# A change to a kernel

A Trainium2 kernel in Tile. Each change is traced through the code before it is run; then its result is given, and at the end why.

## The inputs

From the reference program:

~~~python
kernel_name = 'mk_adj_resnorm_d4_adj_256_1f9602'
~~~

The reference program's inputs, by name, type and shape:

~~~text
x: float32 [4096, 256]
adj: float32 [4096, 4096]
L0_gnn_W: float32 [512, 256]
L0_gnn_b: float32 [256]
L1_gnn_W1: float32 [64, 256]
L1_gnn_W2: float32 [64, 64]
L1_gnn_W3: float32 [64, 256]
L1_gnn_U1: float32 [2, 256, 256]
L1_gnn_U2: float32 [2, 256, 256]
L1_gnn_ln_g: float32 [256]
L1_gnn_ln_b: float32 [256]
L2_gnn_weight: float32 [513, 256]
L2_gnn_bias: float32 [256]
L3_gnn_W: float32 [256, 256]
L3_gnn_b: float32 [256]
~~~

## The kernel

This version passes the check below. Parts that the changes do not touch are left out, as marked.

~~~python
import math
from contextlib import ExitStack
import numpy as np
import concourse.bass as bass
import concourse.tile as tile
from concourse import mybir
from concourse.masks import make_identity
from concourse._compat import with_exitstack
F32 = mybir.dt.float32
I32 = mybir.dt.int32
U8 = mybir.dt.uint8
F8 = mybir.dt.float8e4
U16 = mybir.dt.uint16
BF16 = mybir.dt.bfloat16
F32R = mybir.dt.float32r
AF = mybir.ActivationFunctionType
ALU = mybir.AluOpType
AX = mybir.AxisListType
PSUM = bass.MemoryType.PSUM
DRAM = bass.MemoryType.DRAM
P = 128
D = 256
DA = 64
STEPS = 2
TOP_P = 0.9
LN_EPS = 1e-5
UPPER = -4096
BITS_HI = 0x3F800001
ALL_BITS = 30
NG = 16
PROBES = 5
LATER = (1, 4)
KEPT = 16
MATCHES_LATER = 3
MATCHES = 1
PAD = 8 * MATCHES_LATER
AIM = 0.65
TINY = 1e-18
PER_ONE = 7.0
SLOTS_IN = 9
@with_exitstack
def gnn_stack(ctx, tc, x, adjt, adjn, w0, b0, w1, w2t, w3t, u1t, u2t, ln_g, ln_b, w2, b2, w3, b3, out):
    nc = tc.nc
    N = x.shape[0]
    NT = N // P
    LC = min(512, N)
    NLC = N // LC
    JP = min(8, NT)
    NJP = NT // JP
    J0 = min(4, NT)
    BITS_LO = int(np.array(0.09 / N, np.float32).view(np.int32))
    const = ctx.enter_context(tc.tile_pool(name="const", bufs=1))
    xpool = ctx.enter_context(tc.tile_pool(name="xpool", bufs=1))
    hpool = ctx.enter_context(tc.tile_pool(name="hpool", bufs=1))
    work = ctx.enter_context(tc.tile_pool(name="work", bufs=2))
    dram = ctx.enter_context(tc.tile_pool(name="dram", bufs=1, space=DRAM))
    ps_two = ctx.enter_context(tc.tile_pool(name="ps_two", bufs=1, space=PSUM))
    ps_acc = ctx.enter_context(tc.tile_pool(name="ps_acc", bufs=1, space=PSUM))
    ps_tr = ctx.enter_context(tc.tile_pool(name="ps_tr", bufs=2, space=PSUM))
    ps_lg = ctx.enter_context(tc.tile_pool(name="ps_lg", bufs=2, space=PSUM))
    mm_bank = ps_two.tile([P, 2, D], F32, name="mm_bank")
    acc_bank = ps_two.tile([P, 2, D], F32, name="acc_bank")
    turns = {"mm": 0, "acc": 0}
    def half(bank):
        turns[bank] ^= 1
        return (mm_bank if bank == "mm" else acc_bank)[:, turns[bank], :]
    def load_bcast(pool, src, name):
        t = pool.tile([P, src.shape[0]], F32, name=name)
        nc.scalar.dma_start(t, src[None, :].to_broadcast([P, src.shape[0]]))
        return t
    keys = ExitStack()
    kS = keys.enter_context(tc.tile_pool(name="keys", bufs=1)).tile([P, N], F32R, name="kS")
    ident = const.tile([P, P], F32, name="ident")
    make_identity(nc, ident)
    ones_col = const.tile([P, 1], F32, name="ones_col")
    nc.vector.memset(ones_col, 1.0)
    mhalf = const.tile([P, 1], F32, name="mhalf")
    nc.vector.memset(mhalf, -0.5)
    rs = const.tile([P, NT], F32, name="rs")
    dinv = const.tile([P, NT], F32, name="dinv")
    nef = const.tile([P, NT], F32, name="nef")
    wq_sb = const.tile([P, 2, 2 * DA], F32, name="wq_sb")
    w3t_sb = const.tile([P, 2, 2 * DA], F32, name="w3t_sb")
    x1_d = dram.tile([N, D], F32, name="x1_d")
    x1b_d = dram.tile([N, D], F32, name="x1b_d")
    x2_d = dram.tile([N + P, D], F32, name="x2_d")
    x3_d = dram.tile([N, D], F32, name="x3_d")
    zu_d = dram.tile([N + P, 2 * D], F32, name="zu_d")
    xa_d = dram.tile([N + P, D], F32, name="xa_d")
    xf_d = dram.tile([N, D], F32, name="xf_d")
    list_d = [dram.tile([N + P, 1], I32, name=f"list{n}_d") for n in range(STEPS)]
    adj8_d = [dram.tile([P, NT, P], F8, name=f"adj8_{it}_d") for it in range(NT)]
    h_d = dram.tile([N + P, D], F32, name="h_d")
    k_d = dram.tile([N + P, P], F32, name="k_d")
    blank = const.tile([P, NT], I32, name="blank")
    nc.gpsimd.iota(blank, pattern=[[1, NT]], base=0, channel_multiplier=NT)
    nc.vector.tensor_scalar(blank, blank, P - 1, None, op0=ALU.bitwise_and)
    nc.vector.tensor_scalar(blank, blank, float(N), None, op0=ALU.add)
    def rows(t, it):
        return t[it * P : (it + 1) * P, :]
    def all_rows(t):
        return t.rearrange("(t p) d -> p t d", p=P)
    def load_w(pool, src, name):
        t = pool.tile([P, src.shape[0] // P, src.shape[1]], F32, name=name)
        nc.scalar.dma_start(t, src.rearrange("(c p) o -> p c o", p=P))
        return t
    def adj_piece(pool, src, it, c, tag, jp=JP, bufs=4):
        t = pool.tile([P, jp, P], F32R, tag=tag, name=f"{tag}_{it}_{c}", bufs=bufs)
        nc.gpsimd.dma_start(t, src[it, :, c * jp : (c + 1) * jp, :])
        return t
    def split(up, dst, src, copy=nc.scalar.copy):
        nc.vector.tensor_scalar(up, src.bitcast(I32), UPPER, None, op0=ALU.bitwise_and)
        copy(dst[:, :, :D], up.bitcast(F32))
        nc.vector.tensor_sub(dst[:, :, D:], src, up.bitcast(F32))
    def load_halves(scratch, src, queue, cols=slice(None), ahead=2, copy=nc.scalar.copy):
        xh = hpool.tile([P, NT, 2 * D], F32R, tag="H", name="xh")
        W = J0 * D
        for c in range(NT // J0):
            s = slice(c * J0, (c + 1) * J0)
            t, up = (scratch[:, k * W : (k + 1) * W].rearrange("p (j d) -> p j d", d=D) for k in (c % ahead, ahead + c % 2))
            if queue is None:
                t = src[:, s, :]
            else:
                queue.dma_start(t, all_rows(src)[:, s, cols])
            split(up.bitcast(I32), xh[:, s, :], t, copy)
        return xh
    def adj_matmul(pool, acc, it, halves, piece, each=None):
        for c in range(NJP):
            a = piece(it, c)
            for j in range(JP):
                jt = c * JP + j
                nc.tensor.matmul(acc, a[:, j, :], halves(jt), start=(jt == 0), stop=(jt == NT - 1))
            if each is not None:
                each(c, a)
    def transposed(*srcs):
        n = 2 * len(srcs)
        ps = ps_tr.tile([P, 4, P], F32, tag="tr", name="tr")
        for s, src in enumerate(srcs):
            for c in range(2):
                nc.tensor.transpose(ps[:, 2 * s + c, :], src[:, c * P : (c + 1) * P], ident)
        t = work.tile([P, 4, P], F32, tag="xt", name="xt")
        nc.scalar.copy(t[:, :n, :], ps[:, :n, :])
        return t
    def ln_stats(t):
        st = work.tile([P, 6], F32, tag="bn6", name="bn6")
        nc.vector.bn_stats(st, t)
        mv = work.tile([P, 2], F32, tag="bn2", name="bn2")
        nc.vector.bn_aggr(mv, st)
        ve = work.tile([P, 1], F32, tag="ve", name="ve")
        nc.vector.tensor_scalar(ve, mv[:, 1:2], LN_EPS, None, op0=ALU.add)
        r = work.tile([P, 1], F32, tag="rstd", name="rstd")
        nc.gpsimd.tensor_tensor(r, ve, mhalf, op=ALU.pow)
        return mv, r
    def ln_apply(dst, t, stats):
        mv, r = stats
        nc.vector.tensor_scalar(dst, t, mv[:, 0:1], r, op0=ALU.subtract, op1=ALU.mult)
    def upper(ps):
        up = work.tile([P, P], I32, tag="upk", name="upk", bufs=1)
        nc.vector.tensor_scalar(up, ps.bitcast(I32), UPPER, None, op0=ALU.bitwise_and)
        return up.bitcast(F32)
    def make_keys(xt, dst):
        ps = ps_lg.tile([P, 512], F32, tag="lg", name="k_ps")
        for c in range(2):
            nc.tensor.matmul(ps[:, :P], w3t_sb[:, c, :], xt[:, c, :], start=(c == 0), stop=(c == 1))
        up = upper(ps[:, :P])
        nc.scalar.copy(dst[:DA, :], up[:DA, :])
        nc.vector.tensor_sub(dst[DA:, :], ps[DA:, :P], up[DA:, :])
    with tc.tile_pool(name="l0", bufs=1) as l0, tc.tile_pool(name="l0w", bufs=2) as l0w:
        w1_sb = l0.tile([DA, D], F32, name="w1_sb")
        nc.scalar.dma_start(w1_sb, w1)
        w2t_sb = l0.tile([DA, DA], F32, name="w2t_sb")
        nc.scalar.dma_start(w2t_sb, w2t)
        w0_sb = l0.tile([P, 2, 2 * D], F32, name="w0_sb")
# ... lines 174 to 177 left out
        for c in range(NT // J0):
            t = l0.tile([P, J0, D], F32, tag="in", name="x_in", bufs=SLOTS_IN)
            nc.sync.dma_start(t, all_rows(x)[:, c * J0 : (c + 1) * J0, :])
            x_in.append(t)
        lb_sb = load_bcast(l0, ln_b, "lb_sb")
        b0_sb = load_bcast(l0, b0, "b0_sb")
        for c in range(2):
            ps = half("mm")
            nc.tensor.matmul(ps[:, :DA], w1_sb[:, c * P : (c + 1) * P], w2t_sb, start=True, stop=True)
            for h in range(2):
                nc.scalar.copy(wq_sb[:, c, h * DA : (h + 1) * DA], ps[:, :DA])
        for h in range(2):
            nc.scalar.dma_start(w3t_sb[:, :, h * DA : (h + 1) * DA], w3t.rearrange("(c p) o -> p c o", p=P))
        for t in list_d:
            nc.sync.dma_start(t[:N, :].rearrange("(p k) o -> p (k o)", k=NT), blank)
        x1 = xpool.tile([P, NT, D], F32, tag="X", name="x1")
        y0h = hpool.tile([P, NT, 2 * D], F32R, tag="H", name="y0h")
        deg1 = l0.tile([P, NT], F32, name="deg1")
        ones_bf = l0.tile([P, 1], BF16, name="ones_bf")
        nc.vector.memset(ones_bf, 1.0)
        def l0_weights(it, xt):
            ps = ps_acc.tile([P, 512], F32, tag=("acc", "nef")[it % 2], name="xw_ps")
            for c in range(2):
                nc.tensor.matmul(ps, xt[:, c, :], w0_sb[:, c, :], start=(c == 0), stop=(c == 1))
            up = l0w.tile([P, D], I32, tag="up", name="up")
            nc.vector.tensor_scalar(up, ps[:, :D].bitcast(I32), UPPER, None, op0=ALU.bitwise_and)
            nc.scalar.copy(y0h[:, it, :D], up.bitcast(F32))
            nc.vector.tensor_sub(y0h[:, it, D:], ps[:, :D], up.bitcast(F32))
            nc.vector.tensor_add(x1[:, it, :], ps[:, D:], b0_sb)
        turned = None
        for it in range(NT):
            xt = transposed(x_in[it // J0][:, it % J0, :])
            if turned is not None:
                l0_weights(it - 1, turned)
            turned = xt
        l0_weights(NT - 1, turned)
        def l0_main(it):
            acc = ps_acc.tile([P, 512], F32, tag=("acc", "nef")[it % 2], name="acc")
            a8 = l0.tile([P, NT, P], F8, tag="in", name="a8", bufs=SLOTS_IN)
            for s in (slice(0, NT // 2), slice(NT // 2, NT)):
                nc.gpsimd.dma_start(a8[:, s, :], adjt[it, :, s, :])
                nc.sync.dma_start(adj8_d[it][:, s, :], a8[:, s, :])
            def piece(it, c):
                a = l0w.tile([P, JP, P], F32R, tag="adjt", name="a", bufs=4)
                nc.scalar.copy(a, a8[:, c * JP : (c + 1) * JP, :])
                return a
            adj_matmul(l0w, acc, it, lambda jt: y0h[:, jt, :], piece)
            return acc, column_counts(a8)
        def column_counts(a8):
            pairs = a8.bitcast(U16).rearrange("p j i -> p (j i)")
            W = NT * P // 4
            s = l0w.tile([P, W], U16, tag="sums", name="sums", bufs=1)
            nc.vector.tensor_add(s, pairs[:, :W], pairs[:, W:])
            W //= 2
            nc.vector.tensor_add(s[:, :W], s[:, :W], s[:, W : 2 * W])
            words = s[:, :W].bitcast(I32)
            nc.vector.tensor_scalar(words, words, 3, None, op0=ALU.logical_shift_right)
            while W > P // 2:
                W //= 2
                nc.vector.tensor_add(s[:, :W], s[:, :W], s[:, W : 2 * W])
            counts = l0w.tile([P, P], BF16, tag="counts", name="counts")
            nc.vector.tensor_copy(counts, s[:, :W].bitcast(U8))
            return counts
        def l0_degrees(it, counts):
            pd = half("acc")
            nc.tensor.matmul(pd[:, 0:1], counts, ones_bf, start=True, stop=True)
            deg = l0w.tile([P, 1], I32, tag="deg", name="deg")
            nc.vector.tensor_scalar(deg, pd[:, 0:1], 1.0 / PER_ONE, None, op0=ALU.mult)
            rd = work.tile([P, 1], F32, tag="rdeg", name="rdeg")
            nc.vector.tensor_scalar(rd, deg, 1.0, None, op0=ALU.max)
            nc.vector.reciprocal(rd, rd)
            d1 = deg1[:, it : it + 1]
            nc.vector.tensor_scalar(d1, deg, 1.0, None, op0=ALU.add)
            nc.vector.reciprocal(rs[:, it : it + 1], d1)
            return rd
        def l0_agg(it, acc, rd):
            t = l0w.tile([P, D], F32, tag="agg", name="agg")
            nc.vector.scalar_tensor_tensor(t, acc[:, :D], rd, x1[:, it, :], op0=ALU.mult, op1=ALU.add)
            nc.vector.scalar_tensor_tensor(t, acc[:, D:], rd, t, op0=ALU.mult, op1=ALU.add)
            return t
        def l0_end(it, t):
            xi = l0w.tile([P, D], F32, tag="x0i", name="x0i")
            nc.scalar.dma_start(xi, rows(x, it))
            nc.vector.scalar_tensor_tensor(t, t, 0.0, xi, op0=ALU.max, op1=ALU.add)
            ln_apply(x1[:, it, :], t, ln_stats(t))
            x1b = l0w.tile([P, D], F32, tag="x1b", name="x1b")
            nc.vector.tensor_add(x1b, x1[:, it, :], lb_sb)
            nc.sync.dma_start(rows(x1_d, it), x1[:, it, :])
            nc.sync.dma_start(rows(x1b_d, it), x1b)
        def l0_keys(it):
            make_keys(transposed(x1[:, it, :]), kS[:, it * P : (it + 1) * P])
        acc = None
        for it in range(NT + 1):
            if it >= 1:
                agg = l0_agg(it - 1, acc, l0_degrees(it - 1, counts))
            if it < NT:
                acc, counts = l0_main(it)
            if it >= 3:
                l0_keys(it - 3)
            if it >= 1:
                l0_end(it - 1, agg)
        nc.gpsimd.tensor_tensor(dinv, deg1, mhalf.to_broadcast([P, NT]), op=ALU.pow)
        l0_keys(NT - 2)
        l0_keys(NT - 1)
    with tc.tile_pool(name="l1", bufs=1, reuse_waits="tile") as l1:
        cur = {"late": False, "n": 0, "nef_done": False}
        FIRST = [[range(k * NT // 16, (k + 1) * NT // 16) for k in range(2)]]
        FIRST.append([range(5 * NT // 32, 8 * NT // 32), range(8 * NT // 32, 11 * NT // 32)])
        ones_sq = l1.tile([P, P], F32, name="ones_sq")
        nc.vector.memset(ones_sq, 1.0)
        before = l1.tile([P, P], F32, name="before")
        nc.gpsimd.affine_select(before, ones_sq, pattern=[[1, P]], compare_op=ALU.is_gt, fill=0.0, base=0,
                                channel_multiplier=-1)
        ident_r = l1.tile([P, P], F32R, name="ident_r")
        nc.vector.tensor_copy(ident_r, ident)
        upto = l1.tile([P, PAD], F32, name="upto")
        nc.gpsimd.iota(upto, pattern=[[1, PAD]], base=0, channel_multiplier=0, allow_small_or_imprecise_dtypes=True)
        spare = l1.tile([P, 1], F32, name="spare")
        nc.gpsimd.iota(spare, pattern=[[0, 1]], base=N, channel_multiplier=1, allow_small_or_imprecise_dtypes=True)
        spare0 = l1.tile([P, 1], F32, name="spare0")
        nc.vector.memset(spare0, 0.0)
        ids = l1.tile([P, NT], I32, name="ids")
        nc.gpsimd.iota(ids, pattern=[[P, NT]], base=0, channel_multiplier=1)
        slots_of = [l1.tile([P, NT], I32, name=f"slots{n}") for n in range(STEPS)]
        def load_u(n):
            for name, src in (("u1", u1t), ("u2", u2t)):
                t = l1.tile([P, 2, D], F32, tag=name, name=name)
                nc.scalar.dma_start(t, src[n].rearrange("(c p) o -> p c o", p=P))
                cur[name] = t
        def query(xi, xt=None):
            if xt is None:
                xt = transposed(xi)
            ps = half("mm")
            for c in range(2):
                nc.tensor.matmul(ps[:, :P], wq_sb[:, c, :], xt[:, c, :], start=(c == 0), stop=(c == 1))
            up = upper(ps[:, :P])
            q = [work.tile([P, P], F32R, tag=f"q{k}", name=f"q{k}", bufs=3) for k in range(2)]
            nc.scalar.copy(q[0], up)
            nc.vector.tensor_sub(q[1], ps[:, :P], up)
            return q
        def first_queries(src):
            qs = []
            for i in range(2):
                t = work.tile([P, D], F32, tag="h", name="xq")
                nc.sync.dma_start(t, rows(src, i))
                qs.append(query(t))
            return qs
        def logits_chunk(l, q, c):
            s = slice(c * LC, (c + 1) * LC)
            pl = ps_lg.tile([P, 512], F32, tag="lg", name="lg")
            for k in range(2):
                nc.tensor.matmul(pl[:, :LC], q[k], kS[:, s], start=(k == 0), stop=(k == 1))
            nc.scalar.copy(l[:, s], pl[:, :LC])
        def logits_in(l):
            nc.vector.memset(l[:, N:], -1.0)
            return l
        def small(tag, w=1, dt=F32, bufs=2):
            if cur["late"]:
                return cur["lw"].tile([P, w], dt, tag=tag, name=f"{tag}_l", bufs=2 if w == 1 else 1)
            return work.tile([P, w], dt, tag=tag, name=tag, bufs=bufs)
        GW = max(N // NG, 8)
        ngr = N // GW
        def groups(src, dst, ngr=ngr):
            for g in range(ngr):
                nc.vector.max(dst[:, 8 * g : 8 * g + 8], src[:, g * GW : (g + 1) * GW])
        NQ = 4
        QW = N // NQ
        spare_row = l1.tile([P, 4 * QW], U8, name="spare_row")
        no_e = spare_row[:, 4 * P : 4 * P + QW]
        def sparse(st):
            return cur["n"] == 0 and st["tile"] is not None
# ... lines 349 to 361 left out
        def peak_groups(st):
            st["cand"] = cand = small("cand", 8 * ngr, bufs=1)
            groups(st["e"], cand)
            st["m"] = m = small("m")
            nc.vector.tensor_reduce(m, cand, axis=AX.X, op=ALU.max)
            nc.vector.tensor_scalar(m, m, -1.0, None, op0=ALU.mult)
            st["base"] = None
        def peak(st):
            st["m"] = m = small("m")
            nc.vector.tensor_reduce(m, st["e"][:, :N], axis=AX.X, op=ALU.max)
            nc.vector.tensor_scalar(m, m, -1.0, None, op0=ALU.mult)
# ... lines 373 to 412 left out
        def tops(st, rounds):
            cand = st["cand"]
            W = 8 * rounds
# ... lines 416 to 426 left out
        def pick(st, rounds):
            top, thr, base = st["top"], st["thr"], st["base"]
            W = 8 * rounds
# ... lines 430 to 462 left out
        def whole(st, kept):
            nc.vector.tensor_scalar(kept, kept, 1e-12, None, op0=ALU.max)
            st["sc"] = sc = small("sc")
            nc.vector.reciprocal(sc, kept)
        def flag(st):
            pb = half("mm")
            later = st.get("later")
            if later is None:
                nc.tensor.matmul(pb[:1, 0:1], st["bad"], ones_col, start=True, stop=True)
                st["nb"] = small("nbad", 1, I32)[:1, :]
                nc.scalar.copy(st["nb"], pb[:1, :1])
                return
            nc.tensor.matmul(pb[:, 0:1], ones_sq, st["bad"], start=True, stop=True)
            nc.tensor.matmul(pb[:, 1:2], before, st["bad"], start=True, stop=True)
            sofar, slot = small("sofar"), small("slot")
            nc.vector.tensor_add(sofar, later["base"], pb[:, 0:1])
            i = st["tile"]
            at, rows_i = slots_of[cur["n"]][:, i : i + 1], ids[:, i : i + 1]
            nc.vector.scalar_tensor_tensor(slot, pb[:, 1:2], later["base"], spare, op0=ALU.add, op1=ALU.subtract)
            nc.vector.scalar_tensor_tensor(at, slot, st["bad"], spare, op0=ALU.mult, op1=ALU.add)
            later["base"] = sofar
            if i == NT - 1 and cur["n"] == 0:
                st["to"] = to = small("to_last", 1, I32, 1)
                nc.vector.scalar_tensor_tensor(to, st["bad"], float(P), rows_i, op0=ALU.mult, op1=ALU.add)
            nc.gpsimd.indirect_dma_start(
                out=list_d[cur["n"]], out_offset=bass.IndirectOffsetOnAxis(ap=at, axis=0), in_=rows_i, in_offset=None)
        def bit_by_bit(st):
# ... lines 490 to 515 left out
        def settle(st, loop=False):
# ... lines 517 to 523 left out
            M = 8 * (MATCHES if st["base"] is None else MATCHES_LATER)
# ... lines 525 to 533 left out
            for c in range(NQ):
                q = slice(c * QW, (c + 1) * QW)
                nc.vector.scalar_tensor_tensor(e[:, q], e[:, q], t, e[:, q], op0=ALU.is_ge, op1=ALU.mult,
                                               accum_out=kq[:, c : c + 1])
            kept = small("kept")
            nc.vector.tensor_reduce(kept, kq, axis=AX.X, op=ALU.add)
            whole(st, kept)
        def gather(st, k):
            st["G"][k] = g = cur["w"].tile([P, D], F32, tag="G", name="G", bufs=8)
            nc.gpsimd.indirect_dma_start(
                out=g, out_offset=None, in_=x1_d, in_offset=bass.IndirectOffsetOnAxis(ap=st["at"][:, k : k + 1], axis=0))
        GP = LC // P
        def neighbours(n, i, g, acc_r, pn, xf):
            if g % 2 == 0:
                cur["a8"] = cur["w"].tile([P, 2 * GP, P], F8, tag="adj8", name="adj8", bufs=3)
                nc.sync.dma_start(cur["a8"], adj8_d[i][:, g * GP : (g + 2) * GP, :])
            a = cur["w"].tile([P, GP, P], F32R, tag="adjq", name="adjq", bufs=2)
            nc.scalar.copy(a, cur["a8"][:, g % 2 * GP : (g % 2 + 1) * GP, :])
            for j in range(GP):
                jt = g * GP + j
                nc.tensor.matmul(acc_r, a[:, j, :], xf[:, jt, :], start=(jt == 0), stop=False)
            if g + 1 == NLC:
                nc.tensor.matmul(acc_r, ident_r, xf[:, i, :], start=False, stop=True)
            if pn is not None:
                if g % (NLC // 2) == 0:
                    cur["b8"] = cur["w"].tile([P, NT // 2, P], F8, tag="adjn8", name="adjn8", bufs=2)
                    nc.gpsimd.dma_start(cur["b8"], adjn[i, :, g * GP : g * GP + NT // 2, :])
                k = g % (NLC // 2) * GP
                for j in range(GP):
                    jt = g * GP + j
                    nc.tensor.matmul(pn[:, :P], cur["a8"][:, g % 2 * GP + j, :], cur["b8"][:, k + j, :], start=(jt == 0),
                                     stop=(jt == NT - 1))
        def r_acc(i):
            return ps_acc.tile([P, 512], F32, tag=("acc", "nef")[i % 2 if cur["nef_done"] else 0], name="acc_r", bufs=1)
        def r_end(i, acc_r, pn):
            xf_new = work.tile([P, D], F32, tag="xf_new", name="xf_new", bufs=1)
            nc.scalar.activation(xf_new, acc_r[:, :D], AF.Copy, scale=rs[:, i : i + 1])
            nc.vector.scalar_tensor_tensor(xf_new, acc_r[:, D:], rs[:, i : i + 1], xf_new, op0=ALU.mult, op1=ALU.add)
            if pn is not None:
                junk = spare_row.bitcast(F32)[:, :P]
                nc.vector.scalar_tensor_tensor(junk, pn[:, :P], 1.0, ident, op0=ALU.mult, op1=ALU.mult,
                                               accum_out=nef[:, i : i + 1])
            nc.sync.dma_start(rows(xf_d, i), xf_new)
        def r_product(n, i, xf):
            acc_r, pn = r_acc(i), None
            if n == 0:
                pn = ps_acc.tile([P, 512], F32, tag="nef", name="nef_ps", bufs=1)
            for g in range(NLC):
                neighbours(n, i, g, acc_r, pn, xf)
            r_end(i, acc_r, pn)
        def pieces(n, st, nxt, ops, rs_now=()):
            G = GP
            few = st is not None and sparse(st)
            if st is not None:
                e = st["e"]
                acc_a = half("acc")
                if "xf" not in st:
                    fetch(n, st)
            with_r = st is not None and len(rs_now) > 0
            if with_r:
                i, = rs_now
                acc_r, pn = r_acc(i), None
                if n == 0:
                    pn = ps_acc.tile([P, 512], F32, tag="nef", name="nef_ps", bufs=1)
            ats = {}
            def turn(g):
                ps = ps_tr.tile([P, 4, P], F32, tag="tr", name="at_ps")
                for j in range(G):
                    nc.tensor.transpose(ps[:, j, :], e[:, (g * G + j) * P : (g * G + j + 1) * P], ident)
                at = cur["w"].tile([P, G, P], F32, tag="at", name="at", bufs=2)
                ats[g] = at
                nc.scalar.copy(at[:, :G, :], ps[:, :G, :])
            if st is not None and not few:
                turn(0)
            for g in range(NLC):
                if nxt is not None:
                    logits_chunk(nxt["e"], nxt["q"], g)
                if few:
                    per = KEPT // NLC
                    for k in range(g * per, (g + 1) * per):
                        if k % 4 == 0:
                            dg = cur["w"].tile([P, 4, P], F32, tag="at", name="dg", bufs=2)
                            nc.vector.tensor_mul(dg, ident[:, None, :].to_broadcast([P, 4, P]),
                                                 st["w"][:, k : k + 4, None].to_broadcast([P, 4, P]))
                        nc.tensor.matmul(acc_a, dg[:, k % 4, :], st["G"][k], start=(k == 0), stop=(k == KEPT - 1))
                        if k + 8 < KEPT:
                            gather(st, k + 8)
                elif st is not None:
                    if g + 1 < NLC:
                        turn(g + 1)
                    for j in range(G):
                        jt = g * G + j
                        nc.tensor.matmul(acc_a, ats[g][:, j, :], cur["xa"][:, jt, :], start=(jt == 0),
                                         stop=(jt == NT - 1))
                if with_r:
                    neighbours(n, i, g, acc_r, pn, cur["xf"])
                for f in ops.get(g, ()):
                    f()
            if st is None:
                for i in rs_now:
                    r_product(n, i, cur["xf"])
            else:
                xa_new = work.tile([P, D], F32, tag="xa_new", name="xa_new", bufs=1)
                nc.scalar.activation(xa_new, acc_a, AF.Copy, scale=st["sc"])
                if n + 1 < STEPS:
                    put(xa_d, st, xa_new)
                st["xa"] = xa_new
            if with_r:
                r_end(i, acc_r, pn)
        def put(dst, st, t):
            if "to" in st:
                nc.gpsimd.indirect_dma_start(
                    out=dst, out_offset=bass.IndirectOffsetOnAxis(ap=st["to"][:, 0:1], axis=0), in_=t, in_offset=None)
            else:
                nc.sync.dma_start(rows(dst, st["tile"]), t)
        def fetch(n, st):
            i = st["tile"]
            for key, src in (("xf", xf_d), ("res", h_d if n else x1_d), ("x1", x1b_d)):
                if n == 0 and (key == "x1" or key == "res" and i is not None):
                    continue
                if i is None:
                    st[key] = gathered(src, st, key)
                else:
                    st[key] = work.tile([P, D], F32, tag=key, name=key, bufs=1)
                    nc.sync.dma_start(st[key], rows(src, i))
            if n == 0 and i is not None:
                st["res"] = cur["xa"][:, i, :]
        def gathered(src, st, tag):
            t = work.tile([P, D], F32, tag=tag, name=tag, bufs=1)
            nc.gpsimd.indirect_dma_start(
                out=t, out_offset=None, in_=src[:N, :], in_offset=bass.IndirectOffsetOnAxis(ap=st["from"][:, 0:1], axis=0))
            return t
        def mix(n, st):
# ... lines 667 to 671 left out
            h = work.tile([P, D], F32, tag="h", name="h")
            nc.vector.tensor_add(h, ps, st["res"])
            if n + 1 < STEPS:
# ... lines 675 to 679 left out
                kt = work.tile([P, P], F32, tag="kt", name="kt", bufs=1)
# ... lines 681 to 685 left out
            def s1():
                st["h"] = mix(n, st)
            def s2():
                h = st["h"]
                mv, r = ln_stats(h)
                nc.vector.scalar_tensor_tensor(h, h, mv[:, 0:1], cur["g"], op0=ALU.subtract, op1=ALU.mult)
                nc.vector.scalar_tensor_tensor(h, h, r, st["x1"], op0=ALU.mult, op1=ALU.add)
                ln_apply(h, h, ln_stats(h))
                put(x2_d, st, h)
                if "z" in cur and st["tile"] is None:
                    put(zu_d, st, zu(h))
            return [s1] if n + 1 < STEPS else [s1, s2]
        def z_room(e):
            w = e[:, : 4 * D].rearrange("p (c o) -> p c o", c=2)
            for k in range(2):
                nc.sync.dma_start(w[:, :, k * D : (k + 1) * D],
                                  w2[(1 - k) * D : (2 - k) * D, :].rearrange("(c p) o -> p c o", p=P))
            cur["z"] = {"w": w, "x": e[:, 4 * D : 8 * D].rearrange("p (k o) -> p k o", o=D),
                        "out": e[:, 8 * D : 16 * D].rearrange("p (k o) -> p k o", o=2 * D), "n": 0}
        def zu(x):
            z = cur["z"]
            xt = transposed(x)
            ps = ps_acc.tile([P, 512], F32, tag=("acc", "nef")[z["n"] % 2], name="zu_ps", bufs=1)
            for c in range(2):
                nc.tensor.matmul(ps, xt[:, c, :], z["w"][:, c, :], start=(c == 0), stop=(c == 1))
            out = z["out"][:, z["n"] % 4, :]
            z["n"] += 1
            nc.scalar.copy(out, ps)
            return out
        def zu_tile(i):
            x = cur["z"]["x"][:, i % 4, :]
            nc.sync.dma_start(x, rows(x2_d, i))
            nc.sync.dma_start(rows(zu_d, i), zu(x))
        def take_rows(n, slots, e):
            st = {"tile": None, "e": logits_in(e)}
            st["to"] = to = small("to", 1, I32)
            nc.sync.dma_start(to, list_d[n][slots, :])
            st["from"] = fr = small("from", 1, I32)
            nc.vector.tensor_scalar(fr, to, float(N - 1), None, op0=ALU.min)
            return st, gathered(xa_d if n else x1_d, st, "xf_new")
        def all_logits(st, q):
            for c in range(NLC):
                logits_chunk(st["e"], q, c)
        def put_off(n, k, e, later):
            base = work.tile([P, 1], F32, tag="base", name="base", bufs=2)
# ... lines 731 to 752 left out
        def left_over(n, e, later):
            count = work.tile([P, 1], I32, tag="count_l", name="count_l", bufs=1)
# ... lines 755 to 770 left out
        def run_step(n, es):
# ... lines 772 to 775 left out
            def advance(job):
                cur["late"] = True
                st = next(job["stages"], "end")
                cur["late"] = False
                if st == "end":
                    return True
                if st is not None:
                    job["st"] = st
                return False
# ... lines 785 to 801 left out
            for i in range(-2, NT):
# ... lines 803 to 815 left out
                def at(g, f, *args):
                    ops.setdefault(g, []).append(lambda: f(*args))
# ... lines 818 to 852 left out
                if i in starts:
                    k = starts[i]
                    if len(jobs) > (i == NT - 2):
                        last = finish(jobs.pop(0), last)
                    e = es[NT % 2] if k + 1 == LATER[n] else es[2]
                    jobs.append({"stages": put_off(n, k, e, later)})
                    if i < NT - 2:
                        advance(jobs[-1])
            if n == 0:
# ... lines 862 to 864 left out
                last = []
                cur["late"] = True
                fetch(n, jobs[0]["st"])
                cur["late"] = False
                cur["nef_done"] = True
                for i in range(FIRST[1][0][0]):
                    r_product(1, i, cur["next"])
            todo = []
            if n > 0:
                z_room(es[1 - NT % 2])
                todo = [lambda i=i: zu_tile(i) for i in range(NT)]
            for k, job in enumerate(jobs):
                if k + 1 < len(jobs):
                    last = finish(job, last, beside=todo[: NT // 2])
                    todo = todo[NT // 2 :]
                else:
                    last = finish(job, last, todo)
            for fs in last:
# ... lines 883 to 886 left out
        for n in range(STEPS):
            cur["n"] = n
            with tc.tile_pool(name=f"step{n}", bufs=2, reuse_waits="tile") as cur["w"], \
                    tc.tile_pool(name=f"late{n}", bufs=1, reuse_waits="tile") as cur["lw"]:
                es = [cur["w"].tile([P, N + PAD], F32, tag=f"e{k}", name="e", bufs=1) for k in range(2 + n)]
# ... lines 892 to 895 left out
                else:
# ... lines 897 to 899 left out
                    for c in range(NLC):
                        s = slice(c * GP, (c + 1) * GP)
                        nc.sync.dma_start(k_rows[:, s, :], all_rows(k_d[:N, :])[:, s, :])
                        ps = ps_tr.tile([P, 4, P], F32, tag="tr", name="kt_ps")
                        for j in range(GP):
                            nc.tensor.transpose(ps[:, j, :], k_rows[:, c * GP + j, :], ident)
                        k = kS[:, c * LC : (c + 1) * LC].rearrange("p (j d) -> p j d", d=P)
                        (nc.vector.tensor_copy if c % 2 else nc.scalar.copy)(k, ps[:, :GP, :])
                    cur["xf"] = cur.pop("next")
                    cur["xa"] = xa = xpool.tile([P, NT, D], F32, tag="X", name="xa")
                    for c in range(NJP):
                        s = slice(c * JP, (c + 1) * JP)
                        nc.scalar.dma_start(xa[:, s, :], all_rows(xa_d[:N, :])[:, s, :])
                load_u(n)
                run_step(n, es)
    keys.close()
    with tc.tile_pool(name="l23", bufs=1, reuse_waits="tile") as l23:
        def piece(it, c):
            a8 = l23.tile([P, JP, P], F8, tag="a8", name="a8", bufs=5)
            nc.sync.dma_start(a8, adj8_d[it][:, c * JP : (c + 1) * JP, :])
            a = l23.tile([P, JP, P], F32R, tag="adjt", name="a", bufs=4)
            nc.scalar.copy(a, a8)
            return a
        ahead = [piece(0, c) for c in range(NJP)]
        zh = load_halves(l23.tile([P, 4 * J0 * D], F32, name="scratch"), zu_d[:N, :], nc.sync, slice(0, D))
        w2e_sb = load_bcast(l23, w2[2 * D, :], "w2e_sb")
        b2_sb = load_bcast(l23, b2, "b2_sb")
        w3_sb = load_w(l23, w3, "w3_sb")
        b3_sb = load_bcast(l23, b3, "b3_sb")
        yh = [pool.tile([P, NT // 2, 2 * D], F32R, tag="X", name=f"yh{k}") for k, pool in enumerate((xpool, l23))]
        def y_halves(jt):
            return yh[2 * jt // NT][:, jt % (NT // 2), :]
        def main(it, halves):
            acc = ps_acc.tile([P, 512], F32, tag=("acc", "nef")[it % 2], name="acc")
            adj_matmul(l23, acc, it, halves, lambda it, c: ahead.pop(0) if ahead else piece(it, c))
            return acc
        def l2_end(it, acc):
            nn = l23.tile([P, D], F32, tag="agg", name="agg", bufs=2)
            nc.scalar.copy(nn, acc[:, :D])
            nc.vector.tensor_add(nn, nn, acc[:, D:])
            xi = l23.tile([P, D], F32, tag="res", name="x2i", bufs=2)
            nc.sync.dma_start(xi, rows(x2_d, it))
            u = l23.tile([P, D], F32, tag="u", name="u", bufs=2)
            nc.sync.dma_start(u, rows(zu_d, it)[:, D:])
            nc.vector.tensor_add(xi, xi, b2_sb)
            nc.vector.tensor_add(u, u, xi)
            t = l23.tile([P, D], F32, tag="t", name="t", bufs=2)
            nc.vector.scalar_tensor_tensor(t, w2e_sb, nef[:, it : it + 1], nn, op0=ALU.mult, op1=ALU.add)
            nc.vector.tensor_add(t, t, u)
            x3 = l23.tile([P, D], F32, tag="h", name="x3", bufs=3)
            ln_apply(x3, t, ln_stats(t))
            nc.sync.dma_start(rows(x3_d, it), x3)
            return x3
        def l2_y(it, x3):
            xt = transposed(x3)
            ps = half("mm")
            for c in range(2):
                nc.tensor.matmul(ps, xt[:, c, :], w3_sb[:, c, :], start=(c == 0), stop=(c == 1))
            y = l23.tile([P, 1, D], F32, tag="y", name="y", bufs=2)
            nc.scalar.activation(y[:, 0, :], ps, AF.Copy, scale=dinv[:, it : it + 1])
            up = l23.tile([P, 1, D], I32, tag="up", name="up", bufs=2)
            split(up, y_halves(it)[:, None, :], y)
        def l3_end(it, acc):
            x3 = l23.tile([P, D], F32, tag="res", name="x3i", bufs=2)
            nc.sync.dma_start(x3, rows(x3_d, it))
            a = l23.tile([P, D], F32, tag="agg", name="agg", bufs=2)
            d = dinv[:, it : it + 1]
            nc.scalar.activation(a, acc[:, :D], AF.Copy, scale=d)
            own = y_halves(it).bitcast(F32)
            for part in (own[:, :D], own[:, D:], acc[:, D:]):
                nc.vector.scalar_tensor_tensor(a, part, d, a, op0=ALU.mult, op1=ALU.add)
            nc.vector.tensor_add(a, a, b3_sb)
            nc.vector.scalar_tensor_tensor(a, a, 0.0, x3, op0=ALU.max, op1=ALU.add)
            o = l23.tile([P, D], F32, tag="h", name="o", bufs=3)
            ln_apply(o, a, ln_stats(a))
            nc.sync.dma_start(rows(out, it), o)
        done = []
        for it in range(NT):
            acc = main(it, lambda jt: zh[:, jt, :])
            if it > 1:
                l2_y(it - 2, done.pop(0))
            if it > 0:
                done.append(l2_end(it - 1, last))
            last = acc
        l2_y(NT - 2, done.pop(0))
        l2_y(NT - 1, l2_end(NT - 1, last))
        for it in range(NT):
            acc = main(it, y_halves)
            if it > 0:
                l3_end(it - 1, last)
            last = acc
        l3_end(NT - 1, last)
def kernel(x, adj, L0_gnn_W, L0_gnn_b, L1_gnn_W1, L1_gnn_W2, L1_gnn_W3, L1_gnn_U1, L1_gnn_U2,
# ... lines 993 to 1019 left out
    for name, a in ins.items():
        a = np.ascontiguousarray(a)
        arrays[f"in_{name}"] = a
        args.append(nc.dram_tensor(f"in_{name}", a.shape, mybir.dt.from_np(a.dtype), kind="ExternalInput").ap())
    out = nc.dram_tensor("out", (n, D), F32, kind="ExternalOutput").ap()
# ... lines 1025 to 1029 left out
~~~

## The check

Each version is built for the chip and then run in the instruction-level simulator with its race detector on. The run must end, and the outputs must be finite and agree with the reference within bounds. A version can fail by a data race, a semaphore race, a deadlock, NaN or inf, wrong values, a read of memory that it has not written, or a refusal by the build. The simulator fills memory that was never written with NaN and refuses most reads of bytes that still belong to an earlier tile. Tile gives a tile its slot at its first write; tiles of one tag take their slots in the order in which the code first writes them, while other ready work may be reordered; a deadlock over slots is found when the kernel is built. The race detector takes semaphore waits and drains, with what follows from them, as order. Queue order serves between TensorE's matmuls and transposes, except in the row-tile case below; on another engine it does not order a compute instruction's write after an earlier compute instruction's read, whatever the distance. It also counts as data races, when nothing orders them, two engines on one PSUM bank and 32-partition quadrant, reads included; two matmuls from different row tiles of one tiling mode into one bank and quadrant; and two Pool instructions in which different Q7 cores both read or both write the same 16 partitions, the cores being counted from each operand's start partition. A wait on an engine's compute instruction covers its earlier compute instructions. Most reads of SBUF or PSUM bytes last written under another tensor's name are refused, padding included.

## Change 1, to the kernel above

~~~diff
--- before.py
+++ after.py
@@ -74,6 +74,8 @@
     make_identity(nc, ident)
     ones_col = const.tile([P, 1], F32, name="ones_col")
     nc.vector.memset(ones_col, 1.0)
+    ones_bf = const.tile([P, 1], BF16, name="ones_bf")
+    nc.vector.memset(ones_bf, 1.0)
     mhalf = const.tile([P, 1], F32, name="mhalf")
     nc.vector.memset(mhalf, -0.5)
     rs = const.tile([P, NT], F32, name="rs")
@@ -90,6 +92,7 @@
     xf_d = dram.tile([N, D], F32, name="xf_d")
     list_d = [dram.tile([N + P, 1], I32, name=f"list{n}_d") for n in range(STEPS)]
     adj8_d = [dram.tile([P, NT, P], F8, name=f"adj8_{it}_d") for it in range(NT)]
+    adjn8_d = [dram.tile([P, NT, P], F8, name=f"adjn8_{it}_d") for it in range(NT)]
     h_d = dram.tile([N + P, D], F32, name="h_d")
     k_d = dram.tile([N + P, P], F32, name="k_d")
     blank = const.tile([P, NT], I32, name="blank")
@@ -165,6 +168,21 @@
         up = upper(ps[:, :P])
         nc.scalar.copy(dst[:DA, :], up[:DA, :])
         nc.vector.tensor_sub(dst[DA:, :], ps[DA:, :P], up[DA:, :])
+    def column_counts(pool, a8):
+        pairs = a8.bitcast(U16).rearrange("p j i -> p (j i)")
+        W = NT * P // 4
+        s = pool.tile([P, W], U16, tag="sums", name="sums", bufs=1)
+        nc.vector.tensor_add(s, pairs[:, :W], pairs[:, W:])
+        W //= 2
+        nc.vector.tensor_add(s[:, :W], s[:, :W], s[:, W : 2 * W])
+        words = s[:, :W].bitcast(I32)
+        nc.vector.tensor_scalar(words, words, 3, None, op0=ALU.logical_shift_right)
+        while W > P // 2:
+            W //= 2
+            nc.vector.tensor_add(s[:, :W], s[:, :W], s[:, W : 2 * W])
+        counts = pool.tile([P, P], BF16, tag="counts", name="counts", bufs=2)
+        nc.vector.tensor_copy(counts, s[:, :W].bitcast(U8))
+        return counts
     with tc.tile_pool(name="l0", bufs=1) as l0, tc.tile_pool(name="l0w", bufs=2) as l0w:
         w1_sb = l0.tile([DA, D], F32, name="w1_sb")
         nc.scalar.dma_start(w1_sb, w1)
@@ -193,8 +211,6 @@
         x1 = xpool.tile([P, NT, D], F32, tag="X", name="x1")
         y0h = hpool.tile([P, NT, 2 * D], F32R, tag="H", name="y0h")
         deg1 = l0.tile([P, NT], F32, name="deg1")
-        ones_bf = l0.tile([P, 1], BF16, name="ones_bf")
-        nc.vector.memset(ones_bf, 1.0)
         def l0_weights(it, xt):
             ps = ps_acc.tile([P, 512], F32, tag=("acc", "nef")[it % 2], name="xw_ps")
             for c in range(2):
@@ -222,22 +238,7 @@
                 nc.scalar.copy(a, a8[:, c * JP : (c + 1) * JP, :])
                 return a
             adj_matmul(l0w, acc, it, lambda jt: y0h[:, jt, :], piece)
-            return acc, column_counts(a8)
-        def column_counts(a8):
-            pairs = a8.bitcast(U16).rearrange("p j i -> p (j i)")
-            W = NT * P // 4
-            s = l0w.tile([P, W], U16, tag="sums", name="sums", bufs=1)
-            nc.vector.tensor_add(s, pairs[:, :W], pairs[:, W:])
-            W //= 2
-            nc.vector.tensor_add(s[:, :W], s[:, :W], s[:, W : 2 * W])
-            words = s[:, :W].bitcast(I32)
-            nc.vector.tensor_scalar(words, words, 3, None, op0=ALU.logical_shift_right)
-            while W > P // 2:
-                W //= 2
-                nc.vector.tensor_add(s[:, :W], s[:, :W], s[:, W : 2 * W])
-            counts = l0w.tile([P, P], BF16, tag="counts", name="counts")
-            nc.vector.tensor_copy(counts, s[:, :W].bitcast(U8))
-            return counts
+            return acc, column_counts(l0w, a8)
         def l0_degrees(it, counts):
             pd = half("acc")
             nc.tensor.matmul(pd[:, 0:1], counts, ones_bf, start=True, stop=True)
@@ -280,12 +281,12 @@
         l0_keys(NT - 2)
         l0_keys(NT - 1)
     with tc.tile_pool(name="l1", bufs=1, reuse_waits="tile") as l1:
-        cur = {"late": False, "n": 0, "nef_done": False}
+        cur = {"late": False, "n": 0}
         FIRST = [[range(k * NT // 16, (k + 1) * NT // 16) for k in range(2)]]
         FIRST.append([range(5 * NT // 32, 8 * NT // 32), range(8 * NT // 32, 11 * NT // 32)])
-        ones_sq = l1.tile([P, P], F32, name="ones_sq")
+        ones_sq = l1.tile([P, P], BF16, name="ones_sq")
         nc.vector.memset(ones_sq, 1.0)
-        before = l1.tile([P, P], F32, name="before")
+        before = l1.tile([P, P], BF16, name="before")
         nc.gpsimd.affine_select(before, ones_sq, pattern=[[1, P]], compare_op=ALU.is_gt, fill=0.0, base=0,
                                 channel_multiplier=-1)
         ident_r = l1.tile([P, P], F32R, name="ident_r")
@@ -472,8 +473,10 @@
                 st["nb"] = small("nbad", 1, I32)[:1, :]
                 nc.scalar.copy(st["nb"], pb[:1, :1])
                 return
-            nc.tensor.matmul(pb[:, 0:1], ones_sq, st["bad"], start=True, stop=True)
-            nc.tensor.matmul(pb[:, 1:2], before, st["bad"], start=True, stop=True)
+            bad = small("bad16", 1, BF16)
+            nc.vector.tensor_copy(bad, st["bad"])
+            nc.tensor.matmul(pb[:, 0:1], ones_sq, bad, start=True, stop=True)
+            nc.tensor.matmul(pb[:, 1:2], before, bad, start=True, stop=True)
             sofar, slot = small("sofar"), small("slot")
             nc.vector.tensor_add(sofar, later["base"], pb[:, 0:1])
             i = st["tile"]
@@ -543,7 +546,7 @@
             nc.gpsimd.indirect_dma_start(
                 out=g, out_offset=None, in_=x1_d, in_offset=bass.IndirectOffsetOnAxis(ap=st["at"][:, k : k + 1], axis=0))
         GP = LC // P
-        def neighbours(n, i, g, acc_r, pn, xf):
+        def neighbours(n, i, g, acc_r, edges, xf):
             if g % 2 == 0:
                 cur["a8"] = cur["w"].tile([P, 2 * GP, P], F8, tag="adj8", name="adj8", bufs=3)
                 nc.sync.dma_start(cur["a8"], adj8_d[i][:, g * GP : (g + 2) * GP, :])
@@ -554,33 +557,28 @@
                 nc.tensor.matmul(acc_r, a[:, j, :], xf[:, jt, :], start=(jt == 0), stop=False)
             if g + 1 == NLC:
                 nc.tensor.matmul(acc_r, ident_r, xf[:, i, :], start=False, stop=True)
-            if pn is not None:
-                if g % (NLC // 2) == 0:
-                    cur["b8"] = cur["w"].tile([P, NT // 2, P], F8, tag="adjn8", name="adjn8", bufs=2)
-                    nc.gpsimd.dma_start(cur["b8"], adjn[i, :, g * GP : g * GP + NT // 2, :])
-                k = g % (NLC // 2) * GP
-                for j in range(GP):
-                    jt = g * GP + j
-                    nc.tensor.matmul(pn[:, :P], cur["a8"][:, g % 2 * GP + j, :], cur["b8"][:, k + j, :], start=(jt == 0),
-                                     stop=(jt == NT - 1))
+            if edges and g % (NLC // 2) == 0:
+                half = slice(g * GP, g * GP + NT // 2)
+                t = cur["w"].tile([P, NT // 2, P], F8, tag="adjn8", name="adjn8", bufs=2)
+                nc.gpsimd.dma_start(t, adjn[i, :, half, :])
+                keep_edges(adjn8_d[i][:, half, :], t)
+        def keep_edges(dst=None, src=None):
+            if "edges" in cur:
+                nc.sync.dma_start(*cur.pop("edges"))
+            if dst is not None:
+                cur["edges"] = dst, src
         def r_acc(i):
-            return ps_acc.tile([P, 512], F32, tag=("acc", "nef")[i % 2 if cur["nef_done"] else 0], name="acc_r", bufs=1)
-        def r_end(i, acc_r, pn):
+            return ps_acc.tile([P, 512], F32, tag=("acc", "nef")[i % 2], name="acc_r", bufs=1)
+        def r_end(i, acc_r):
             xf_new = work.tile([P, D], F32, tag="xf_new", name="xf_new", bufs=1)
             nc.scalar.activation(xf_new, acc_r[:, :D], AF.Copy, scale=rs[:, i : i + 1])
             nc.vector.scalar_tensor_tensor(xf_new, acc_r[:, D:], rs[:, i : i + 1], xf_new, op0=ALU.mult, op1=ALU.add)
-            if pn is not None:
-                junk = spare_row.bitcast(F32)[:, :P]
-                nc.vector.scalar_tensor_tensor(junk, pn[:, :P], 1.0, ident, op0=ALU.mult, op1=ALU.mult,
-                                               accum_out=nef[:, i : i + 1])
             nc.sync.dma_start(rows(xf_d, i), xf_new)
         def r_product(n, i, xf):
-            acc_r, pn = r_acc(i), None
-            if n == 0:
-                pn = ps_acc.tile([P, 512], F32, tag="nef", name="nef_ps", bufs=1)
+            acc_r = r_acc(i)
             for g in range(NLC):
-                neighbours(n, i, g, acc_r, pn, xf)
-            r_end(i, acc_r, pn)
+                neighbours(n, i, g, acc_r, n == 0, xf)
+            r_end(i, acc_r)
         def pieces(n, st, nxt, ops, rs_now=()):
             G = GP
             few = st is not None and sparse(st)
@@ -592,9 +590,7 @@
             with_r = st is not None and len(rs_now) > 0
             if with_r:
                 i, = rs_now
-                acc_r, pn = r_acc(i), None
-                if n == 0:
-                    pn = ps_acc.tile([P, 512], F32, tag="nef", name="nef_ps", bufs=1)
+                acc_r = r_acc(i)
             ats = {}
             def turn(g):
                 ps = ps_tr.tile([P, 4, P], F32, tag="tr", name="at_ps")
@@ -626,7 +622,7 @@
                         nc.tensor.matmul(acc_a, ats[g][:, j, :], cur["xa"][:, jt, :], start=(jt == 0),
                                          stop=(jt == NT - 1))
                 if with_r:
-                    neighbours(n, i, g, acc_r, pn, cur["xf"])
+                    neighbours(n, i, g, acc_r, n == 0, cur["xf"])
                 for f in ops.get(g, ()):
                     f()
             if st is None:
@@ -639,7 +635,7 @@
                     put(xa_d, st, xa_new)
                 st["xa"] = xa_new
             if with_r:
-                r_end(i, acc_r, pn)
+                r_end(i, acc_r)
         def put(dst, st, t):
             if "to" in st:
                 nc.gpsimd.indirect_dma_start(
@@ -866,7 +862,7 @@
                 cur["late"] = True
                 fetch(n, jobs[0]["st"])
                 cur["late"] = False
-                cur["nef_done"] = True
+                keep_edges()
                 for i in range(FIRST[1][0][0]):
                     r_product(1, i, cur["next"])
             todo = []
@@ -914,13 +910,30 @@
                 run_step(n, es)
     keys.close()
     with tc.tile_pool(name="l23", bufs=1, reuse_waits="tile") as l23:
-        def piece(it, c):
+        def piece(it, c, edges=False):
             a8 = l23.tile([P, JP, P], F8, tag="a8", name="a8", bufs=5)
             nc.sync.dma_start(a8, adj8_d[it][:, c * JP : (c + 1) * JP, :])
+            if edges:
+                both(it, c, a8)
             a = l23.tile([P, JP, P], F32R, tag="adjt", name="a", bufs=4)
             nc.scalar.copy(a, a8)
             return a
-        ahead = [piece(0, c) for c in range(NJP)]
+        def edge_row(it):
+            b8 = l23.tile([P, NT, P], F8, tag="b8", name="b8", bufs=2)
+            nc.scalar.dma_start(b8, adjn8_d[it])
+            return b8
+        def both(it, c, a8):
+            b = edge_rows[it][:, c * JP : (c + 1) * JP, :].bitcast(I32)
+            nc.gpsimd.tensor_tensor(b, b, a8.bitcast(I32), op=ALU.bitwise_and)
+        def edge_count(it):
+            counts = column_counts(l23, edge_rows.pop(it))
+            ps = half("acc")
+            nc.tensor.matmul(ps[:, 0:1], counts, ones_bf, start=True, stop=True)
+            n = l23.tile([P, 1], I32, tag="edges", name="edges", bufs=2)
+            nc.vector.tensor_scalar(n, ps[:, 0:1], 1.0 / PER_ONE, None, op0=ALU.mult)
+            nc.vector.tensor_copy(nef[:, it : it + 1], n)
+        edge_rows = {0: edge_row(0), 1: edge_row(1)}
+        ahead = [piece(0, c, True) for c in range(NJP)]
         zh = load_halves(l23.tile([P, 4 * J0 * D], F32, name="scratch"), zu_d[:N, :], nc.sync, slice(0, D))
         w2e_sb = load_bcast(l23, w2[2 * D, :], "w2e_sb")
         b2_sb = load_bcast(l23, b2, "b2_sb")
@@ -929,9 +942,9 @@
         yh = [pool.tile([P, NT // 2, 2 * D], F32R, tag="X", name=f"yh{k}") for k, pool in enumerate((xpool, l23))]
         def y_halves(jt):
             return yh[2 * jt // NT][:, jt % (NT // 2), :]
-        def main(it, halves):
+        def main(it, halves, edges=False):
             acc = ps_acc.tile([P, 512], F32, tag=("acc", "nef")[it % 2], name="acc")
-            adj_matmul(l23, acc, it, halves, lambda it, c: ahead.pop(0) if ahead else piece(it, c))
+            adj_matmul(l23, acc, it, halves, lambda it, c: ahead.pop(0) if ahead else piece(it, c, edges))
             return acc
         def l2_end(it, acc):
             nn = l23.tile([P, D], F32, tag="agg", name="agg", bufs=2)
@@ -975,7 +988,10 @@
             nc.sync.dma_start(rows(out, it), o)
         done = []
         for it in range(NT):
-            acc = main(it, lambda jt: zh[:, jt, :])
+            acc = main(it, lambda jt: zh[:, jt, :], True)
+            edge_count(it)
+            if it + 2 < NT:
+                edge_rows[it + 2] = edge_row(it + 2)
             if it > 1:
                 l2_y(it - 2, done.pop(0))
             if it > 0:
~~~

### Trace

1. Hunks in order.
- `ones_bf` moves from l0 to `const`.
- `adjn8_d`: NT new DRAM tiles [P, NT, P] F8.
- `column_counts(pool, a8)` moves outward. Its tags are `sums` (bufs=1) and `counts` (bufs=2).
- `nef_done` goes. `ones_sq` and `before` become BF16, and `flag` gains the tile `bad16`.
- `neighbours` drops the `pn` matmuls. It loads `adjn` halves and hands them to `keep_edges`, which stores them one call late.
- `r_acc` now always alternates `acc` and `nef`. `r_end` drops the diagonal sum.
- In run_step, `keep_edges()` replaces `nef_done`.
- In l23, `edge_row` adds tag `b8` (bufs=2). `both` is a Pool AND. `edge_count` writes `nef` and adds tags `sums`, `counts` and `edges`.

2. `ones_bf` and l0. The memset precedes every matmul that reads it, and `const` stays open to the end, so l23 may read it. In l0 `counts` keeps 2 buffers, which was the l0w default. Closed.

3. `flag`. `bad` is written by `nc.vector.tensor_copy(bad, st["bad"])` just before both matmuls. If the marks are 0 or 1, BF16 holds them exactly and the sums of at most 128 land in fp32 PSUM. `pb[:, 0:1]` is a complete group before the second `start=True` clears bits, and clearing leaves data alone (PSUM page of the Trainium skill). Whether omitted lines use `ones_sq` with an F32 partner is not visible.

4. Size of N. `z_room` slices `e[:, 8 * D : 16 * D]`, reaching column 4096, and e has N + 24 columns. With N a multiple of the 512-column chunks, N is at least 4096. The H tile takes NT*512*4 bytes, which at N=8192 would be 128 KiB beside a 64 KiB X tile and 32 KiB of kS, more than SBUF. So N=4096, NT=32, JP=8, NJP=4, NLC=8, GP=4.

5. Does the late store lose a tile? For i=0, g=0 the first tile is loaded and left pending. At g=4 the second is loaded, then `nc.sync.dma_start(*cur.pop("edges"))` stores the first. At i=1, g=0 the third tile reuses slot 0, whose reader, the first store, was already issued in program order. The final `keep_edges()` stores i=31, columns 16:32. The following r_products pass n=1, so `edges` is false. The local name `half` shadows the function only inside `neighbours`, which never calls it. No loss and no slot cycle.

6. Are the edge counts the same quantity? The old diagonal was the sum over p, j of a8[p,j,i]*b8[p,j,i]. For 0/1 values in F8, 1.0 is 0x38, and the AND gives the product. Two U16 additions give at most 4*56=224 per byte. The shift by 3 leaves at most 28, and three halvings (W 512 to 64) give at most 224. BF16 holds these, and 1/7 restores the count. `nef[:, it]` is written in `edge_count(it)` before `l2_end(it)` one trip later. Values agree.

7. Lifetimes of `b8`. Rows 0 and 1 take both slots. Row 2 is requested after `edge_count(0)`, whose first `tensor_add` is the last reader of row 0's slot. Row 31 is requested at it=29. `both` runs before `column_counts` through Tile's dependencies on the same tile. The Pool AND touches no PSUM and each core keeps its own partitions. Whether the builder admits `bitwise_and` on Pool for int32 is something the Trainium skill does not say; this stays a risk.

8. Space in l23: is there room for the new tags? Bytes per partition before the change, inside l23:
- a8 5*1024 = 5120
- adjt 4*4096 = 16384
- scratch 4*4*256*4 = 16384
- w2e, b2, b3 = 3072
- w3 = 2048
- yh1 16*512*4 = 32768
- agg, res, u, t, y, up 6*2048 = 12288
- h 3*1024 = 3072

Sum 91136. The new tags are b8 2*4096 = 8192, sums 1024*2 = 2048, counts 2*256 = 512, and edges about 64. Together they are 10816, giving 101952.

9. Pools still open beside it. H is 32*512*4 = 65536 and X is 32768. `const` is ident 512, wq 1024, w3t 1024, rs, dinv, nef and blank 512, and three small ones 96: 3168. `keys.close()` freed kS. Running sum: 203424.

10. `work`, printed tags only: xt 4096, q0 and q1 3072, h 2048, xf_new and xa_new 2048, xf, res and x1 3072, upk 512, kt 512, and cand 8*16*4 = 512. That is 15872. The small ones (bn6, bn2, ve, rstd, rdeg, m, sc, kept, base and others) add 64 each, so at least 576. `work` is thus at least 16448.

11. Total: 203424 + 16448 = 219872 bytes. The Trainium skill's SBUF page gives 224 KiB less 16 KiB of DMA scratch, about 208 KiB. The excess is about 7,000 bytes. The same sum before the change is about 209056, which fits with roughly 3.9 KB to spare, so the count agrees with a passing predecessor. The l0 phase, with 9 `in` slots of 4096, also comes to about 206 KB, consistent with that limit. Omitted lines of `work` can only add.

12. Could the excess vanish? The pool tags hold separate slots, and the l23 yh half is its own tile beside the X slot in xpool. The removed code freed only 1 KiB of l0 and l1 material, none of it live here. The shortage stays.

13. Weighing. The rewritten counts, late stores and slot order hold. The l23 pool grows by 10816 bytes where about 3.9 KB was free, and that is met at build on every schedule. The Pool AND is a second possible refusal of the same kind. The forecast is that the build refuses the kernel for lack of SBUF space.

Verdict before the run: the build refuses it (chance of passing: 14 in 100).

### Result

The version was refused by the build.

~~~text
AssertionError: tensor_tensor on nc.gpsimd: bitwise_and on dt.int32 tiles has no Pool-engine integer datapath (neuron-cc: NCC_EBIR039 "Integer operation bitwise_and with dtype int32 not supported on Pool engine"); the 32-bit integer ops there are add, subtract, mult, divide and pow; the bit-vector ops and bypass run on nc.vector.tensor_tensor, mod and abs_max on neither engine's tensor_tensor
  line 1042, in kernel: gnn_stack(tc, *args, out)
  line 936, in gnn_stack: ahead = [piece(0, c, True) for c in range(NJP)]
  line 917, in piece: both(it, c, a8)
  line 927, in both: nc.gpsimd.tensor_tensor(b, b, a8.bitcast(I32), op=ALU.bitwise_and)
~~~

## Trying a fix

Step 7 names the fault: `both` asks `nc.gpsimd.tensor_tensor` for `bitwise_and` on int32, and the message sends bit-vector ops to `nc.vector`. Step 11's space excess, about 7,000 bytes, could show next, so `scratch` also moves into the l23 slot that `yh1` fills later.

~~~diff
--- before.py
+++ after.py
@@ -925,5 +925,5 @@
         def both(it, c, a8):
             b = edge_rows[it][:, c * JP : (c + 1) * JP, :].bitcast(I32)
-            nc.gpsimd.tensor_tensor(b, b, a8.bitcast(I32), op=ALU.bitwise_and)
+            nc.vector.tensor_tensor(b, b, a8.bitcast(I32), op=ALU.bitwise_and)
         def edge_count(it):
             counts = column_counts(l23, edge_rows.pop(it))
@@ -935,5 +935,5 @@
         edge_rows = {0: edge_row(0), 1: edge_row(1)}
         ahead = [piece(0, c, True) for c in range(NJP)]
-        zh = load_halves(l23.tile([P, 4 * J0 * D], F32, name="scratch"), zu_d[:N, :], nc.sync, slice(0, D))
+        zh = load_halves(l23.tile([P, 4 * J0 * D], F32, tag="X", name="scratch"), zu_d[:N, :], nc.sync, slice(0, D))
         w2e_sb = load_bcast(l23, w2[2 * D, :], "w2e_sb")
         b2_sb = load_bcast(l23, b2, "b2_sb")
~~~

The Vector engine has the int32 AND, and the raw bits it leaves are those that `column_counts` expects. Sharing tag `X` takes 16384 bytes from l23, so step 11's total of 219872 falls to 203488, below about 208 KiB. `scratch` is last read in `load_halves`, and `yh1` is first written at row 16, so the slot order has no cycle. What remains is a fault that the early refusal hid, likely small beside these two. Chance of passing: 80 in 100.

The patched version passed the check.

The run confirms the Vector AND and shows that the patched version fits and its shared slot builds; it was not run on a chip. The patch cures the refusal, adds no wait to `both` beyond its data, and gives up running the AND on Pool. The `tag="X"` hunk makes `yh1` wait for the last reader of `scratch`. No run tested that hunk alone, so its need is not proven. No other printed Pool call uses a bitwise operation.

## Why change 1 failed

The rule that decides the case comes from the message: a `tensor_tensor` operation on int32 tiles that Pool's integer path lacks is refused as the call is traced, before any later tile is requested. Before the change no such call existed. The edge counts came from the `pn` matmuls and a `scalar_tensor_tensor` against `ident`, and the kernel's printed bitwise operations were all issued on `nc.vector`.

On a chip. The build refuses this version, so no program exists and nothing reaches a chip.

The trace in hindsight. The forecast of a refusal was right, but by a wrong cause. Steps 8 to 12 decided it, with 101952 + 65536 + 32768 + 3168 + 16448 = 219872 against about 208 KiB. The sum recounts, but no message shows a shortage, so it stays unproven.

Step 7 asked about the real cause and left it as "a risk"; the result settles that doubt as the refusal.

Step 12 is false in "freed only 1 KiB": the two BF16 tiles free 2*256 = 512 bytes, besides the moved `ones_bf`.

Step 13 ranks the AND "second"; it was met first. Step 3 and the `work` total in steps 10 and 11 touch left-out lines.

The patched version takes 16384 bytes out of that sum, which leaves 203488, so its pass does not tell whether 219872 would have been refused.

To carry over. When a change adds a Pool `tensor_tensor` on int32 views, check its operation against the message's list: add, subtract, mult, divide and pow are admitted, while bitwise ops belong on `nc.vector`. An operand check raised as the call is traced comes before any question of space in tiles requested later.
